# A change to a kernel

A Trainium2 kernel in Tile. Each change is traced through the code before it is run; then its result is given, and at the end why.

## The inputs

From the reference program:

~~~python
kernel_name = 'mk_hybrid_d1_jaxref_r4_7a97df'
~~~

The reference program's inputs, by name, type and shape:

~~~text
L0_attn_a_x: float32 [8, 512, 256]
L0_attn_a_c_attn_w: float32 [768, 256]
L0_attn_a_c_attn_b: float32 [768]
L0_attn_a_q2l_w: float32 [32, 16]
L0_attn_a_q2l_b: float32 [32]
L0_attn_a_kv2l_w: float32 [32, 16]
L0_attn_a_kv2l_b: float32 [32]
L0_attn_a_l2o_w: float32 [16, 32]
L0_attn_a_l2o_b: float32 [16]
L0_attn_a_wqk_w: float32 [32, 32]
L0_attn_a_wqk_b: float32 [32]
L0_attn_a_cproj_w: float32 [256, 256]
L0_attn_a_cproj_b: float32 [256]
L0_attn_b_gamma: float32 [256]
L0_attn_b_beta: float32 [256]
L0_attn_b_in_w: float32 [256, 1024]
L0_attn_b_conv_w: float32 [512, 4]
L0_attn_b_conv_b: float32 [512]
L0_attn_b_xproj_w: float32 [512, 96]
L0_attn_b_dt_w: float32 [64, 512]
L0_attn_b_dt_b: float32 [512]
L0_attn_b_A_log: float32 [512, 16]
L0_attn_b_D_skip: float32 [512]
L0_attn_b_conv_w_b: float32 [512, 4]
L0_attn_b_conv_b_b: float32 [512]
L0_attn_b_xproj_w_b: float32 [512, 96]
L0_attn_b_dt_w_b: float32 [64, 512]
L0_attn_b_dt_b_b: float32 [512]
L0_attn_b_A_log_b: float32 [512, 16]
L0_attn_b_D_skip_b: float32 [512]
L0_attn_b_merge_w: float32 [1024, 512]
L0_attn_b_out_w: float32 [512, 256]
L0_ffn_w_gate: float32 [704, 256]
L0_ffn_w_up: float32 [704, 256]
L0_ffn_w_down: float32 [256, 704]
~~~

## The kernel

This version passes the check below. Parts that the changes do not touch are left out, as marked.

~~~python
from contextlib import ExitStack
import numpy as np
import concourse.bass as bass
import concourse.tile as tile
from concourse import mybir
from concourse._compat import with_exitstack
F32 = mybir.dt.float32
FPR = mybir.dt.float32r
BF16 = mybir.dt.bfloat16
I32 = mybir.dt.int32
AF = mybir.ActivationFunctionType
ALU = mybir.AluOpType
AX = mybir.AxisListType
P = 128
T = 512
C = 256
NT = T // P
NH = 16
HD = 16
LAT = 32
INNER = 512
ND = INNER // P
NS = 16
DTR = 64
FF = 704
HF = FF // 2
NEG = -1.0e30
_PRE = "L0_attn_a_", "L0_attn_b_", "L0_ffn_"
def shape_constants():
# ... lines 30 to 33 left out
    cos = np.tile(cos.T, (4, 1))
    sin = np.tile(sin.T, (4, 1))
# ... lines 36 to 39 left out
    lo = np.where(p[None, :] < p[:, None], NEG, 0.0).astype(np.float32)
# ... lines 41 to 52 left out
def tile_hybrid(ctx: ExitStack, tc: tile.TileContext, w: dict, consts: bass.AP, out: bass.AP):
    nc = tc.nc
    V, S, G, PE = nc.vector, nc.scalar, nc.gpsimd, nc.tensor
    x_in = w["x"]
    B = x_in.shape[0]
    _, offs = shape_constants()
    cp = ctx.enter_context(tc.tile_pool(name="cp", bufs=1))
    wk = ctx.enter_context(tc.tile_pool(name="wk", bufs=2))
    ps = ctx.enter_context(tc.tile_pool(name="ps", bufs=4, space=bass.MemoryType.PSUM))
    dr = ctx.enter_context(tc.tile_pool(name="dr", bufs=2, space=bass.MemoryType.DRAM))
    cnt = [0]
    TB = 5
    TC = 6
    NH4 = 3
    NKS = 1
    def const(shape, dt, tag):
        return cp.tile(shape, dt, tag=tag, name=tag)
    def work(shape, dt, tag, bufs=2):
        cnt[0] += 1
        return wk.tile(shape, dt, tag=tag, name=f"{tag}_{cnt[0]}", bufs=bufs)
    BANKS = {"pa": 2, "pb": 3, "pp": 1, "y0": 1, "y1": 1}
    def psum(tag="pb"):
        cnt[0] += 1
        return ps.tile([P, 512], F32, tag=tag, name=f"{tag}_{cnt[0]}", bufs=BANKS[tag])
    def mm(o, L, R, start=True, stop=True, **kw):
        if isinstance(L, tuple):
            PE.matmul(o, L[0], R[0], start=start, stop=False, **kw)
            PE.matmul(o, L[0], R[1], start=False, stop=False, **kw)
            PE.matmul(o, L[1], R[0], start=False, stop=stop, **kw)
        else:
            PE.matmul(o, L, R, start=start, stop=stop, **kw)
# ... lines 84 to 88 left out
    def cview(n):
        o, k = offs[n]
        return cst[:, o : o + k]
# ... lines 92 to 94 left out
    idb = const([P, P], BF16, "idb")
    upb = const([P, P], BF16, "upb")
    lob = const([P, P], BF16, "lob")
# ... lines 98 to 100 left out
    ones = work([P, P], F32, "hff", 2)
# ... lines 102 to 104 left out
    def transpose(o, i, n=None):
        k = i.shape[0]
        PE.transpose(o, i, ident[:k, :k])
    def split_rows(dst, row, n):
        hl = work([1, 2, 512], FPR, "h", NH4)
        S.copy(hl[:, 0, :n], row)
        V.tensor_tensor(hl[:, 1, :n], row, hl[:, 0, :n].bitcast(F32), ALU.subtract)
        nc.sync.dma_start(dst[0:1, :n].bitcast(F32), hl[:, 0, :n].bitcast(F32))
        nc.sync.dma_start(dst[1:2, :n].bitcast(F32), hl[:, 1, :n].bitcast(F32))
    wv = [const([P, 2, 256], FPR, f"wv{i}") for i in range(2)]
    wcp = const([P, 2, 256], F32, "wcp")
    bf2 = const([2, C], FPR, "bf2")
    bcol = const([P, 4, 4], F32, "bcol")
    wqk_d = dr.tile([4, 4, P, 2, 2, P], F32, tag="wqkd", name="wqk_d", bufs=1)
    win_d = dr.tile([8, P, 2, P], F32, tag="wind", name="win_d", bufs=1)
    wqkT = const([P, P], F32, "wqkT")
    wqkb = const([P, 1], F32, "wqkb")
    VW = HD + 1
    vs = const([P, NT, NH * VW + 16], F32, "vs")
    G.memset(vs, 1.0)
    ksts = [const([98, 4, T], FPR, f"kst{i}") for i in range(NKS)]
    for kst in ksts:
        V.tensor_copy(kst[96:98, :, :], ones[96:98, 0:1, None].to_broadcast([2, 4, T]))
    def prep_attention():
        caw = work([P, 6, C], F32, "u", 2)
        nc.sync.dma_start(caw, w["c_attn_w"].rearrange("(a p) c -> p a c", p=P))
# ... lines 131 to 152 left out
        for h in range(4):
            s = slice(h * LAT, (h + 1) * LAT)
            nc.sync.dma_start(lbc[s, 0:1], w["q2l_b"].rearrange("(d o) -> d o", o=1), allow_slow_non_contiguous=True)
            nc.sync.dma_start(lbc[s, 1:2], w["kv2l_b"].rearrange("(d o) -> d o", o=1), allow_slow_non_contiguous=True)
        cpb = work([1, C], F32, "tmp", TB)
        nc.sync.dma_start(cpb, w["cproj_b"].rearrange("(o d) -> o d", o=1))
        isq = float(np.float32(LAT) ** np.float32(-0.5))
        V.tensor_scalar(wqkb, wqkb, isq, None, ALU.mult)
        V.tensor_scalar(wqr, wqr, isq, None, ALU.mult)
        def blockdiag(dst, src, mask, n, k):
            V.tensor_tensor(
                dst.rearrange("p (h k) -> p h k", h=n),
                src[:, None, :].to_broadcast([P, n, k]),
                mask[:, :, None].to_broadcast([P, n, k]),
                ALU.mult,
            )
# ... lines 169 to 182 left out
        blockdiag(bdm, msb, m8, 8, HD)
        for half in range(2):
            for q, (bd, base) in enumerate(((bdq, 0), (bdk, 2))):
                st = [work([P, 2, 2, 2, P], FPR, "h", NH4) for _ in range(2)]
                for ct in range(2):
                    o = psum()
                    PE.matmul(o[:, :256], caw[:, base + half, ct * P : (ct + 1) * P], bd, start=True, stop=True)
                    og = o[:, :256].rearrange("p (g l) -> p g l", g=2)
                    oe = og.rearrange("p g (l two) -> p g l two", two=2)
                    wr = work([P, 2, P], F32, "tmp", TB)
                    we = wr.rearrange("p g (l two) -> p g l two", two=2)
                    V.tensor_scalar(we[:, :, :, 0], oe[:, :, :, 1], -1.0, None, ALU.mult)
                    V.tensor_copy(we[:, :, :, 1], oe[:, :, :, 0])
                    for r, src in ((0, og), (1, wr)):
                        S.copy(st[r][:, :, 0, ct, :], src)
                        V.tensor_tensor(st[r][:, :, 1, ct, :], src, st[r][:, :, 0, ct, :].bitcast(F32), ALU.subtract)
                for r in range(2):
                    for g in range(2):
                        nc.sync.dma_start(wqk_d[2 * q + r, half * 2 + g], st[r][:, g].bitcast(F32))
            for ct in range(2):
                o = psum()
                PE.matmul(o[:, :P], caw[:, 4 + half, ct * P : (ct + 1) * P], bdm, start=True, stop=True)
                hs = slice(half * P, (half + 1) * P)
                S.copy(wv[0][:, ct, hs], o[:, :P])
                V.tensor_tensor(wv[1][:, ct, hs], o[:, :P], wv[0][:, ct, hs].bitcast(F32), ALU.subtract)
        for q, (bd, base) in enumerate(((bdq, 0), (bdk, 2))):
            for g in range(4):
                o = psum()
                PE.matmul(o[:, 0:1], bd[:, (g % 2) * P : (g % 2 + 1) * P], cab[:, base + g // 2 : base + g // 2 + 1],
                          start=True, stop=True)
                V.tensor_tensor(bcol[:, 2 * q, g : g + 1], o[:, 0:1], lbc[:, q : q + 1], ALU.add)
# ... lines 214 to 218 left out
        for ct in range(2):
# ... lines 220 to 228 left out
        for half in range(2):
# ... lines 230 to 233 left out
        for half in range(2):
# ... lines 235 to 237 left out
        split_rows(bf2, row[:, :C], C)
    def newton_rsqrt(dst, v, n, th):
        q = work([P, n], F32, "nrq" + th, 2)
        V.tensor_scalar(dst.bitcast(I32), v.bitcast(I32), -0.5, 1597463007.0, ALU.mult, ALU.add)
        for _ in range(3):
# ... lines 243 to 245 left out
            V.tensor_tensor(dst, dst, q, ALU.mult)
    def layernorm(dst, src, th=""):
        st = work([P, NT, 6], F32, "lnst" + th, 2)
        mv = work([P, NT, 2], F32, "lnmv" + th, 2)
        for i in range(NT):
            V.bn_stats(st[:, i, :], src[:, i, :])
        for i in range(NT):
            V.bn_aggr(mv[:, i, :], st[:, i, :])
        ve = work([P, NT], F32, "lnve" + th, 2)
        r = work([P, NT], F32, "lnr" + th, 2)
        V.tensor_scalar(ve, mv[:, :, 1], 1e-5, None, ALU.add)
        newton_rsqrt(r, ve, NT, th)
        nm = work([P, NT], F32, "lnnm" + th, 2)
        V.tensor_tensor(nm, mv[:, :, 0], r, ALU.mult)
        V.tensor_scalar(nm, nm, -1.0, None, ALU.mult)
        for i in range(NT):
            S.activation(dst[:, i, :], src[:, i, :], AF.Identity, bias=nm[:, i : i + 1], scale=r[:, i : i + 1])
    def token_transpose(dst, src, lo=None, tag="pb"):
        for ct in range(2):
            o = psum(tag)
            for i in range(NT):
                transpose(o[:, i * P : (i + 1) * P], src[:, i, ct * P : (ct + 1) * P])
            S.copy(dst[:, ct, :], o)
            if lo is not None:
                V.tensor_tensor(lo[:, ct, :], o, dst[:, ct, :].bitcast(F32), ALU.subtract)
    def attention(b, scr):
        xn = work([P, NT, C], F32, "xn", 1)
        nc.sync.dma_start(xn, x_in[b].rearrange("(a p) c -> p a c", p=P))
        layernorm(xn, xn)
        yield
        xT = [work([P, 2, T], FPR, "xT", 1), work([P, 2, T], FPR, "xTl", 1)]
        token_transpose(xT[0], xn, xT[1], "pa")
        for i in range(NT):
            o = psum("pa")
            ti = slice(i * P, (i + 1) * P)
            for ct in range(2):
                mm(o[:, :C], (xT[0][:, ct, ti], xT[1][:, ct, ti]), (wv[0][:, ct, :], wv[1][:, ct, :]), start=(ct == 0), stop=(ct == 1))
            S.copy(vs[:, i, : NH * VW].rearrange("p (h d) -> p h d", h=NH)[:, :, :HD],
                   o[:, :C].rearrange("p (h d) -> p h d", h=NH))
        y = work([P, NT, NH, HD], F32, "xn", 1)
        yield
        for g in range(4):
            yield from attention_group(b, g, xT, y)
        for i in range(NT):
            yf = y[:, i].rearrange("p h d -> p (h d)")
            o = psum("pa")
            for ct in range(2):
                transpose(o[:, ct * P : (ct + 1) * P], yf[:, ct * P : (ct + 1) * P])
            yT = work([P, 2, P], F32, "yT", 2)
            S.copy(yT.rearrange("p a t -> p (a t)"), o[:, :C])
            o = psum("pa")
            for ct in range(2):
                mm(o[:, :C], yT[:, ct, :], wcp[:, ct, :], start=(ct == 0), stop=False)
            PE.matmul(o[:, :C], onesr, bf2[:, :C], start=False, stop=True)
            xr = work([P, C], F32, "yT", 2)
            nc.sync.dma_start(xr, x_in[b, i * P : (i + 1) * P, :])
            V.tensor_tensor(xr, o[:, :C], xr, ALU.add)
            nc.sync.dma_start(scr["x1"][i * P : (i + 1) * P, :], xr)
            yield
    def roped(xT, g, q):
        ts_ = []
        for r, tab in ((0, cos_t), (1, sin_t)):
            wp = work([P, 2, 2, P], FPR, "wp", 2)
            nc.sync.dma_start(wp.bitcast(F32), wqk_d[2 * q + r, g])
            o = psum("pa")
            for ct in range(2):
                mm(o, (wp[:, 0, ct, :], wp[:, 1, ct, :]), (xT[0][:, ct, :], xT[1][:, ct, :]), start=(ct == 0), stop=(ct == 1))
            t = work([P, T], F32, "tmp", TB)
            V.scalar_tensor_tensor(t, o, bcol[:, 2 * q + r, g : g + 1], tab, ALU.add, ALU.mult)
            ts_.append(t)
        G.tensor_tensor(ts_[0], ts_[0], ts_[1], ALU.add)
        return ts_[0]
    def stack(dst, hl, order, g):
        cnt[0] += 1
        d = dr.tile([4, LAT, 2, T], F32, tag="hld", name=f"hld_{cnt[0]}", bufs=4)
        nc.sync.dma_start(d.rearrange("h l a t -> (h l) a t"), hl.bitcast(F32))
        for r, k in enumerate(order):
            nc.sync.dma_start(dst[r * LAT : (r + 1) * LAT, :, :].bitcast(F32), d[:, :, k, :].rearrange("h l t -> l h t"))
    def attention_group(b, g, xT, y):
        k = roped(xT, g, 1)
        kst = ksts[g % NKS]
        qst = work([98, 4, T], FPR, "qst", NKS)
        hl = work([P, 2, T], FPR, "hl", 1)
        S.copy(hl[:, 0, :], k)
        G.tensor_tensor(hl[:, 1, :], k, hl[:, 0, :].bitcast(F32), ALU.subtract)
        stack(kst, hl, (0, 0, 1), g)
        yield
        q = roped(xT, g, 0)
        o = psum("pa")
        PE.matmul(o, wqkT, q, start=True, stop=True)
        hl = work([P, 2, T], FPR, "hl", 1)
        S.activation(hl[:, 0, :], o, AF.Identity, bias=wqkb[:, 0:1])
        V.scalar_tensor_tensor(hl[:, 1, :], o, wqkb[:, 0:1], hl[:, 0, :].bitcast(F32), ALU.add, ALU.subtract)
        stack(qst, hl, (0, 1, 0), g)
        yield
        M = work([P, 4, NT], F32, "mx", 2)
        def scores(o, j, qt):
            n = (qt + 1) * P
            PE.matmul(o[:, :n], qst[:96, j, qt * P : (qt + 1) * P], kst[:96, j, :n], start=True, stop=False)
            PE.matmul(o[:, qt * P : n], idb, upb, start=False, stop=True)
            V.tensor_reduce(M[:, j, qt : qt + 1], o[:, :n], AX.X, ALU.max, negate=True)
        for j in range(4):
            for qt in range(NT - 1, -1, -1):
                scores(psum("pa"), j, qt)
            yield
        o = psum("pa")
        transpose(o[:16, :P], M.rearrange("p a h -> p (a h)"))
        mhl = work([16, 2, P], FPR, "yT", 2)
        S.copy(mhl[:, 0, :], o[:16, :P])
        V.tensor_tensor(mhl[:, 1, :], o[:16, :P], mhl[:, 0, :].bitcast(F32), ALU.subtract)
        cnt[0] += 1
        md = dr.tile([2, 4, NT, P], F32, tag="md", name=f"md_{cnt[0]}", bufs=4)
        nc.sync.dma_start(md.rearrange("a h q p -> (h q) a p"), mhl.bitcast(F32))
        nc.sync.dma_start(qst[96:98, :, :].bitcast(F32), md.rearrange("a h q p -> a h (q p)"))
        yield
        po = psum("pa")
        for kt in range(NT):
            pts = []
            n = (NT - kt) * P
            for j in range(4):
                o = psum("pa")
                PE.matmul(o[:, :n], kst[:, j, kt * P : (kt + 1) * P], qst[:, j, kt * P :], start=True, stop=False)
                PE.matmul(o[:, :P], idb, lob, start=False, stop=True)
                pt = work([P, T], F32, "pt", 4)
                S.activation(pt[:, :n], o[:, :n], AF.Exp)
                pts.append(pt)
            for j in range(4):
                h = g * 4 + j
                PE.matmul(
                    po[j * 32 : (j + 1) * 32, kt * P :], vs[:, kt, h * VW : h * VW + 32], pts[j][:, :n],
                    start=(kt == 0), stop=(kt == NT - 1), tile_position=(0, j * 32),
                )
            yield
        osb = work([P, T], F32, "tmp", TB)
        S.copy(osb, po)
        o = psum("pa")
        for i in range(NT):
            transpose(o[:, i * P : (i + 1) * P], osb[:, i * P : (i + 1) * P])
        o4 = o.rearrange("p (i h d) -> p i h d", i=NT, h=4)
        rd = work([P, NT, 4, 1], F32, "rd", 2)
        V.reciprocal(rd, o4[:, :, :, HD : HD + 1])
        V.tensor_tensor(y[:, :, g * 4 : (g + 1) * 4, :], o4[:, :, :, :HD], rd.to_broadcast([P, NT, 4, HD]), ALU.mult)
    def fp4(dst, src, n, tag, twice=False, pp=P):
        nb = n // 16
        eng = G
        mx = work([P, FF // 16], F32, "qmx", 2)[:pp, :nb]
        s3 = src.rearrange("p (b k) -> p b k", k=16)
        V.tensor_reduce(mx, s3, AX.X, ALU.max, apply_absolute_value=True)
        ns = work([P, FF // 16], F32, "qns", 2)[:pp, :nb]
        V.tensor_scalar(ns, mx, -1.0 / 6.0, -2e-12 if twice else -1e-12, ALU.mult, ALU.min)
        rs = work([P, FF // 16], F32, "qrs", 2)[:pp, :nb]
        V.reciprocal(rs, ns)
        V.tensor_scalar(rs, rs, 1.0 - 2.0**-23, None, ALU.mult)
        v = work([P, FF], F32, "qv", 2)[:pp, :n]
        a = work([P, FF], F32, "qa", 1)[:pp, :n]
        eng.tensor_tensor(v.rearrange("p (b k) -> p b k", k=16), s3, rs[:, :, None].to_broadcast([pp, nb, 16]), ALU.mult)
        V.tensor_scalar(a.bitcast(I32), v.bitcast(I32), 0x7F800000, None, ALU.bitwise_and)
        V.tensor_scalar(a, a, 1.0, 1.5 * 2.0**22, ALU.max, ALU.mult)
        V.tensor_tensor(v, a, v, ALU.add)
        V.tensor_tensor(v, v, a, ALU.subtract)
        eng.tensor_tensor(dst.rearrange("p (b k) -> p b k", k=16), v.rearrange("p (b k) -> p b k", k=16),
                          ns[:, :, None].to_broadcast([pp, nb, 16]), ALU.mult)
    wgu = const([P, 2, 2, FF], F32, "wgu")
    wdn = const([P, 6, C], F32, "wdn")
    def prep_ffn():
        for k, nm in enumerate(("w_gate", "w_up")):
            for hb in range(2):
                st = work([88, 2, 2, C], F32, "h", NH4)
                nc.sync.dma_start(
                    st.rearrange("p a e c -> p (a e) c"),
                    w[nm][hb * HF : (hb + 1) * HF, :].rearrange("(a p) c -> p a c", p=88),
                )
                for a in range(2):
                    sa = st[:, a].rearrange("p e c -> p (e c)")
                    fp4(sa, sa, 2 * C, "qw", pp=88)
                q = st.rearrange("p a e c -> p (a e c)")
                for ct in range(2):
                    o = psum()
                    for a in range(4):
                        transpose(o[:, a * 88 : (a + 1) * 88], q[:, a * C + ct * P : a * C + (ct + 1) * P])
                    S.copy(wgu[:, ct, k, hb * HF : (hb + 1) * HF], o[:, :HF])
        for a in range(2):
            q = work([P, FF], F32, "hff", 2)
            nc.sync.dma_start(q, w["w_down"][a * P : (a + 1) * P, :])
            fp4(q, q, FF, "qw")
            for half in range(2):
                o = psum()
                for k in range(3):
                    kt = half * 3 + k
                    n = min(P, FF - kt * P)
                    transpose(o[:n, k * P : (k + 1) * P], q[:, kt * P : kt * P + n])
                for k in range(3):
                    kt = half * 3 + k
                    n = min(P, FF - kt * P)
                    S.copy(wdn[:n, kt, a * P : (a + 1) * P], o[:n, k * P : (k + 1) * P])
    def ffn(src, dst):
        xn = work([P, NT, C], F32, "fxn", 1)
# ... lines 443 to 445 left out
        for i in range(0, NT, 2):
            sl = xn[:, i : i + 2, :].rearrange("p a c -> p (a c)")
            fp4(sl, sl, 2 * C, "qx")
            yield
        xT = work([P, 2, T], F32, "fxT", 1)
        token_transpose(xT, xn)
        hs_ = {}
        for i in range(NT + 1):
# ... lines 454 to 473 left out
            for lo_, hi_ in ((0, 4), (4, 6)):
# ... lines 475 to 478 left out
                if lo_ == 0:
                    S.copy(hT[:, 0:4, :].rearrange("p a t -> p (a t)"), o)
                else:
                    S.copy(hT[:, 4, :], o[:, :P])
                    S.copy(hT[:64, 5, :], o[:64, P : 2 * P])
            xr = work([P, C], F32, "xrf", 2)
            nc.sync.dma_start(xr, src[i * P : (i + 1) * P, :])
            o = psum()
            for kt in range(6):
                n = min(P, FF - kt * P)
                mm(o[:, :C], hT[:n, kt, :], wdn[:n, kt, :], start=(kt == 0), stop=(kt == 5))
            V.scalar_tensor_tensor(xr, o[:, :C], 0.5, xr, ALU.mult, ALU.add)
# ... lines 491 to 494 left out
    wout_d = dr.tile([P, ND, C], F32, tag="woutd", name="wout_d", bufs=1)
    wxp_d = dr.tile([2, P, ND, 96], F32, tag="wxpd", name="wxp_d", bufs=1)
# ... lines 497 to 500 left out
    NA = 2
    TH = T // 2
# ... lines 503 to 509 left out
    G.memset(dbt, 1.0)
    def prep_mamba():
        gb = work([P, 2, 2], F32, "gb", 1)
        nc.sync.dma_start(gb[:, 0, :], w["gamma"].rearrange("(a p) -> p a", p=P), allow_slow_non_contiguous=True)
        nc.sync.dma_start(gb[:, 1, :], w["beta"].rearrange("(a p) -> p a", p=P), allow_slow_non_contiguous=True)
        o = psum()
        win = work([P, 2, 2 * INNER], F32, "dt", 2)
        nc.sync.dma_start(win, w["in_w"].rearrange("(a p) n -> p a n", p=P))
        for m in range(8):
            for ct in range(2):
                PE.matmul(o[:, m : m + 1], win[:, ct, m * P : (m + 1) * P], gb[:, 1, ct : ct + 1],
                          start=(ct == 0), stop=(ct == 1))
        V.tensor_copy(bin_, o[:, :8])
        V.tensor_scalar(binh, bin_, 0.5, None, ALU.mult)
        for ct in range(2):
            V.tensor_scalar(win[:, ct, :], win[:, ct, :], gb[:, 0, ct : ct + 1], None, ALU.mult)
        nc.sync.dma_start(win_d.rearrange("m p a n -> p a m n"), win.rearrange("p a (m n) -> p a m n", m=8))
        wout = work([P, ND, C], F32, "h", NH4)
        nc.sync.dma_start(wout, w["out_w"].rearrange("(a p) n -> p a n", p=P))
        V.tensor_scalar(wout, wout, 0.5, None, ALU.mult)
        nc.sync.dma_start(wout_d, wout)
        for d, sx in enumerate(("", "_b")):
            wxp = work([P, ND, 96], F32, "tmpA", 3)
            nc.sync.dma_start(wxp, w["xproj_w" + sx].rearrange("(a p) n -> p a n", p=P))
            V.tensor_scalar(wxp, wxp, 0.5, None, ALU.mult)
            V.tensor_scalar(wxp[:, :, DTR : DTR + NS], wxp[:, :, DTR : DTR + NS], 0.5, None, ALU.mult)
            nc.sync.dma_start(wxp_d[d], wxp)
            nc.sync.dma_start(Aneg[:, d], w["A_log" + sx].rearrange("(a p) n -> p a n", p=P))
            nc.sync.dma_start(Dh[:, d, :], w["D_skip" + sx].rearrange("(a p) -> p a", p=P), allow_slow_non_contiguous=True)
            nc.sync.dma_start(cw[:, d], w["conv_w" + sx].rearrange("(a p) k -> p a k", p=P))
            nc.sync.dma_start(cb[:, d, :], w["conv_b" + sx].rearrange("(a p) -> p a", p=P), allow_slow_non_contiguous=True)
        S.activation(Aneg, Aneg, AF.Exp)
        V.tensor_scalar(Aneg, Aneg, -1.0, None, ALU.mult)
        V.tensor_scalar(Dh, Dh, 0.5, None, ALU.mult)
    def conv(d, m, xs, dst):
        def tap(k):
            o = k if d == 0 else 6 - k
            return xs[:, o : o + T]
        acc = work([P, T], F32, "tmpB", TC)
        S.activation(acc, tap(3), AF.Identity, bias=cb[:, d, m : m + 1], scale=cw[:, d, m, 3:4])
        for k in range(3):
            V.scalar_tensor_tensor(acc, tap(k), cw[:, d, m, k : k + 1], acc, ALU.mult, ALU.add)
        S.activation(dst, acc, AF.Tanh, scale=0.5)
        V.scalar_tensor_tensor(dst, dst, 1.0, acc, ALU.add, ALU.mult)
    def mamba_pre(src, scr):
        xn = work([P, NT, C], F32, "fxn", 1)
        nc.sync.dma_start(xn, src.rearrange("(a p) c -> p a c", p=P))
        layernorm(xn, xn, "f")
        for i in range(NT):
            xr = work([P, C], F32, "xrf", 2)
            nc.sync.dma_start(xr, src[i * P : (i + 1) * P, :])
            G.tensor_tensor(xr, xr, xn[:, i, :], ALU.add)
            nc.sync.dma_start(scr["x3"][i * P : (i + 1) * P, :], xr)
        yield
        layernorm(xn, xn, "f")
        xT = work([P, 2, T], F32, "fxT", 1)
        token_transpose(xT, xn)
        yield
        for m in range(8):
            wp = work([P, 2, P], F32, "xrf", 2)
            nc.sync.dma_start(wp, win_d[m])
            o = psum()
            for ct in range(2):
                mm(o, wp[:, ct, :], xT[:, ct, :], start=(ct == 0), stop=(ct == 1))
            if m < ND:
                xs = xsb[m % 2]
# ... lines 576 to 582 left out
            else:
# ... lines 584 to 587 left out
                V.scalar_tensor_tensor(zb, th, 1.0, zb, ALU.add, ALU.mult)
                nc.sync.dma_start(scr["sz"][m - ND], zb)
                yield
    def merge(scr):
        gt = []
        for mp in range(2):
            mg = [psum() for _ in range(2)]
            for kt in range(8):
                wp = work([P, 2 * P], F32, "tmpB", TC)
                nc.sync.dma_start(wp, w["merge_w"][kt * P : (kt + 1) * P, mp * 2 * P : (mp + 1) * 2 * P])
                yp = work([P, T], F32, "tmpB", TC)
                nc.sync.dma_start(yp, scr["y"][kt])
                for e in range(2):
                    mm(mg[e], wp[:, e * P : (e + 1) * P], yp, start=(kt == 0), stop=(kt == 7))
            for e in range(2):
                sz = work([P, T], F32, "tmpB", TC)
                nc.sync.dma_start(sz, scr["sz"][2 * mp + e])
                V.tensor_tensor(sz, mg[e], sz, ALU.mult)
                gt.append(sz)
            yield
        wout = work([P, ND, C], F32, "fxT", 1)
        nc.sync.dma_start(wout, wout_d)
        for i in range(NT):
            o = psum()
            xr = work([P, C], F32, "xrf", 2)
            nc.sync.dma_start(xr, scr["x3"][i * P : (i + 1) * P, :])
            for kt in range(ND):
                mm(o[:, :C], gt[kt][:, i * P : (i + 1) * P], wout[:, kt, :], start=(kt == 0), stop=(kt == ND - 1))
            V.tensor_tensor(xr, o[:, :C], xr, ALU.add)
            nc.sync.dma_start(scr["x4"][i * P : (i + 1) * P, :], xr)
            yield
    def ssm_prep(b, d, scr):
        u = work([P, ND, T], F32, "u", 2)
        nc.sync.dma_start(u, scr["xc"][4 * d : 4 * d + 4].rearrange("m p t -> p m t"))
        sx = ("", "_b")[d]
        wxp = work([P, ND, 96], F32, "tmpA", 3)
        nc.sync.dma_start(wxp, wxp_d[d])
        wdt = work([DTR + 1, INNER], F32, "tmpA", 3)
        nc.sync.dma_start(wdt[:DTR, :], w["dt_w" + sx])
        nc.sync.dma_start(wdt[DTR : DTR + 1, :], w["dt_b" + sx].rearrange("(o n) -> o n", o=1))
        o = psum("pp")
        for m in range(ND):
            mm(o[:96, :], wxp[:, m, :], u[:, m, :], start=(m == 0), stop=(m == ND - 1))
        S.copy(dbt[:DTR, :], o[:DTR, :])
        bc = work([32, T], F32, "tmpA", 3)
        S.copy(bc, o[DTR:96, :])
        bcd = dr.tile([NS, 2, T], F32, tag="bcd", name=f"bcd_{b}_{d}", bufs=3)
        nc.sync.dma_start(bcd.rearrange("n k t -> k n t"), bc)
        dt = work([P, ND, T], F32, "dt", 2)
        prep[(b, d)] = dt, u, bcd
        for m in range(ND):
            o = psum("pp")
            PE.matmul(o, wdt[:, m * P : (m + 1) * P], dbt, start=True, stop=True)
            ex = work([P, T], F32, "tmpA", 3)
            lg = work([P, T], F32, "tmpA", 3)
# ... lines 643 to 651 left out
            yield
    def ssm(b, d, scr):
        dt, u, bcd = prep[(b, d)]
        lo, z = (1, 0) if d == 0 else (0, TH)
# ... lines 656 to 703 left out
    def scratch(b):
        def d(n, shape):
            return dr.tile(shape, F32, tag="s" + n, name=f"s{n}_{b}", bufs=5)
        return {"x1": d("x1", [T, C]), "x2": d("x2", [T, C]), "x3": d("x3", [T, C]), "x4": d("x4", [T, C]),
                "xc": d("xc", [8, P, T]), "sz": d("sz", [4, P, T]), "y": d("y", [8, P, T])}
    def thread_a(b):
        if b < B:
            scrs[b] = scratch(b)
            yield from attention(b, scrs[b])
    def thread_b(done, new):
        if 0 <= done < B:
            yield from merge(scrs[done])
            yield from ffn(scrs[done]["x4"], out[done])
        if new < B:
            if new == 0:
                prep_ffn()
            yield from ffn(scrs[new]["x1"], scrs[new]["x2"])
            if new == 0:
                prep_mamba()
            yield from mamba_pre(scrs[new]["x2"], scrs[new])
    def interleave(*gens):
        runs = []
        for n, g in gens:
            runs.append([0.0, n, g])
        tot = max(n for n, _ in gens)
        for r in range(tot):
            for run in runs:
                run[0] += run[1] / tot
                while run[0] >= 1.0 - 1e-9:
                    run[0] -= 1.0
                    next(run[2], None)
            yield
        for run in runs:
            for _ in run[2]:
                yield
    def thread_s(b):
        for d in range(2):
            nb, nd = (b, 1) if d == 0 else (b + 1, 0)
            nxt = ssm_prep(nb, nd, scrs[nb]) if nb < B else iter(())
            for k, _ in enumerate(ssm(b, d, scrs[b])):
                if k >= PREP_AT and k % 2 == 0:
                    next(nxt, None)
                yield
            for _ in nxt:
                pass
    NA_, NB_, NS_ = 54, 110, 64
    PREP_AT = 14
    prep = {}
    prep_attention()
    scrs = {}
    for _ in thread_a(0):
        pass
    for _ in interleave((NA_, thread_a(1)), (NB_ // 2, thread_b(-1, 0))):
        pass
    for _ in ssm_prep(0, 0, scrs[0]):
        pass
    for _ in interleave((NA_, thread_a(2)), (NB_ // 2, thread_b(-1, 1))):
        pass
    for b in range(B):
        for _ in interleave((NS_, thread_s(b)), (NA_, thread_a(b + 3)), (NB_, thread_b(b - 1, b + 2))):
            pass
    for _ in thread_b(B - 1, B):
        pass
_A = ["x", "c_attn_w", "c_attn_b", "q2l_w", "q2l_b", "kv2l_w", "kv2l_b", "l2o_w", "l2o_b", "wqk_w", "wqk_b", "cproj_w", "cproj_b"]
_M = ["gamma", "beta", "in_w", "conv_w", "conv_b", "xproj_w", "dt_w", "dt_b", "A_log", "D_skip", "conv_w_b", "conv_b_b",
      "xproj_w_b", "dt_w_b", "dt_b_b", "A_log_b", "D_skip_b", "merge_w", "out_w"]
_F = ["w_gate", "w_up", "w_down"]
_INS = [("L0_attn_a_" + n, n) for n in _A] + [("L0_attn_b_" + n, n) for n in _M] + [("L0_ffn_" + n, n) for n in _F]
def kernel(**inputs):
# ... lines 773 to 779 left out
    for full, short in _INS:
        a = _np.ascontiguousarray(inputs[full])
        arrays[f"in_{short}"] = a
        args[short] = nc.dram_tensor(f"in_{short}", a.shape, _mybir.dt.from_np(a.dtype), kind="ExternalInput").ap()
    ct, _ = shape_constants()
    arrays["consts"] = ct
    cst = nc.dram_tensor("consts", ct.shape, _mybir.dt.from_np(ct.dtype), kind="ExternalInput").ap()
    shape = arrays["in_x"].shape
    out = nc.dram_tensor("out_0", shape, _mybir.dt.from_np(_np.dtype("float32")), kind="ExternalOutput").ap()
# ... lines 789 to 793 left out
~~~

## The check

Each version is built for the chip and then run in the instruction-level simulator with its race detector on. The run must end, and the outputs must be finite and agree with the reference within bounds. A version can fail by a data race, a semaphore race, a deadlock, NaN or inf, wrong values, a read of memory that it has not written, or a refusal by the build. The simulator fills memory that was never written with NaN and refuses most reads of bytes that still belong to an earlier tile. Tile gives a tile its slot at its first write; tiles of one tag take their slots in the order in which the code first writes them, while other ready work may be reordered; a deadlock over slots is found when the kernel is built. The race detector takes semaphore waits and drains, with what follows from them, as order. Queue order serves between TensorE's matmuls and transposes, except in the row-tile case below; on another engine it does not order a compute instruction's write after an earlier compute instruction's read, whatever the distance. It also counts as data races, when nothing orders them, two engines on one PSUM bank and 32-partition quadrant, reads included; two matmuls from different row tiles of one tiling mode into one bank and quadrant; and two Pool instructions in which different Q7 cores both read or both write the same 16 partitions, the cores being counted from each operand's start partition. A wait on an engine's compute instruction covers its earlier compute instructions. Most reads of SBUF or PSUM bytes last written under another tensor's name are refused, padding included.

## Change 1, to the kernel above

~~~diff
--- before.py
+++ after.py
@@ -1,3 +1,4 @@
+import itertools
 from contextlib import ExitStack
 import numpy as np
 import concourse.bass as bass
@@ -61,16 +62,16 @@
     ps = ctx.enter_context(tc.tile_pool(name="ps", bufs=4, space=bass.MemoryType.PSUM))
     dr = ctx.enter_context(tc.tile_pool(name="dr", bufs=2, space=bass.MemoryType.DRAM))
     cnt = [0]
-    TB = 5
+    TB = 4
     TC = 6
+    XB = 3
     NH4 = 3
-    NKS = 1
     def const(shape, dt, tag):
         return cp.tile(shape, dt, tag=tag, name=tag)
     def work(shape, dt, tag, bufs=2):
         cnt[0] += 1
         return wk.tile(shape, dt, tag=tag, name=f"{tag}_{cnt[0]}", bufs=bufs)
-    BANKS = {"pa": 2, "pb": 3, "pp": 1, "y0": 1, "y1": 1}
+    BANKS = {"pa": 2, "po": 1, "pb": 3, "y0": 1, "y1": 1}
     def psum(tag="pb"):
         cnt[0] += 1
         return ps.tile([P, 512], F32, tag=tag, name=f"{tag}_{cnt[0]}", bufs=BANKS[tag])
@@ -111,20 +112,20 @@
         V.tensor_tensor(hl[:, 1, :n], row, hl[:, 0, :n].bitcast(F32), ALU.subtract)
         nc.sync.dma_start(dst[0:1, :n].bitcast(F32), hl[:, 0, :n].bitcast(F32))
         nc.sync.dma_start(dst[1:2, :n].bitcast(F32), hl[:, 1, :n].bitcast(F32))
-    wv = [const([P, 2, 256], FPR, f"wv{i}") for i in range(2)]
+    wv = const([P, 2, 256], F32, "wv")
     wcp = const([P, 2, 256], F32, "wcp")
     bf2 = const([2, C], FPR, "bf2")
     bcol = const([P, 4, 4], F32, "bcol")
-    wqk_d = dr.tile([4, 4, P, 2, 2, P], F32, tag="wqkd", name="wqk_d", bufs=1)
+    wqk_d = dr.tile([2, 4, P, 2, 2, P], F32, tag="wqkd", name="wqk_d", bufs=1)
     win_d = dr.tile([8, P, 2, P], F32, tag="wind", name="win_d", bufs=1)
     wqkT = const([P, P], F32, "wqkT")
     wqkb = const([P, 1], F32, "wqkb")
     VW = HD + 1
     vs = const([P, NT, NH * VW + 16], F32, "vs")
     G.memset(vs, 1.0)
-    ksts = [const([98, 4, T], FPR, f"kst{i}") for i in range(NKS)]
+    ksts = [const([98, 2, T], FPR, f"kst{i}") for i in range(2)]
     for kst in ksts:
-        V.tensor_copy(kst[96:98, :, :], ones[96:98, 0:1, None].to_broadcast([2, 4, T]))
+        V.tensor_copy(kst[96:98, :, :], ones[96:98, 0:1, None].to_broadcast([2, 2, T]))
     def prep_attention():
         caw = work([P, 6, C], F32, "u", 2)
         nc.sync.dma_start(caw, w["c_attn_w"].rearrange("(a p) c -> p a c", p=P))
@@ -154,7 +155,7 @@
             s = slice(h * LAT, (h + 1) * LAT)
             nc.sync.dma_start(lbc[s, 0:1], w["q2l_b"].rearrange("(d o) -> d o", o=1), allow_slow_non_contiguous=True)
             nc.sync.dma_start(lbc[s, 1:2], w["kv2l_b"].rearrange("(d o) -> d o", o=1), allow_slow_non_contiguous=True)
-        cpb = work([1, C], F32, "tmp", TB)
+        cpb = work([1, C], F32, "yT", 2)
         nc.sync.dma_start(cpb, w["cproj_b"].rearrange("(o d) -> o d", o=1))
         isq = float(np.float32(LAT) ** np.float32(-0.5))
         V.tensor_scalar(wqkb, wqkb, isq, None, ALU.mult)
@@ -183,28 +184,22 @@
         blockdiag(bdm, msb, m8, 8, HD)
         for half in range(2):
             for q, (bd, base) in enumerate(((bdq, 0), (bdk, 2))):
-                st = [work([P, 2, 2, 2, P], FPR, "h", NH4) for _ in range(2)]
+                st = work([P, 2, 2, 2, P], F32, "h", NH4)
                 for ct in range(2):
                     o = psum()
                     PE.matmul(o[:, :256], caw[:, base + half, ct * P : (ct + 1) * P], bd, start=True, stop=True)
                     og = o[:, :256].rearrange("p (g l) -> p g l", g=2)
                     oe = og.rearrange("p g (l two) -> p g l two", two=2)
-                    wr = work([P, 2, P], F32, "tmp", TB)
-                    we = wr.rearrange("p g (l two) -> p g l two", two=2)
+                    we = st[:, :, 1, ct, :].rearrange("p g (l two) -> p g l two", two=2)
+                    S.copy(st[:, :, 0, ct, :], og)
                     V.tensor_scalar(we[:, :, :, 0], oe[:, :, :, 1], -1.0, None, ALU.mult)
                     V.tensor_copy(we[:, :, :, 1], oe[:, :, :, 0])
-                    for r, src in ((0, og), (1, wr)):
-                        S.copy(st[r][:, :, 0, ct, :], src)
-                        V.tensor_tensor(st[r][:, :, 1, ct, :], src, st[r][:, :, 0, ct, :].bitcast(F32), ALU.subtract)
-                for r in range(2):
-                    for g in range(2):
-                        nc.sync.dma_start(wqk_d[2 * q + r, half * 2 + g], st[r][:, g].bitcast(F32))
+                for g in range(2):
+                    nc.sync.dma_start(wqk_d[q, half * 2 + g], st[:, g])
             for ct in range(2):
                 o = psum()
                 PE.matmul(o[:, :P], caw[:, 4 + half, ct * P : (ct + 1) * P], bdm, start=True, stop=True)
-                hs = slice(half * P, (half + 1) * P)
-                S.copy(wv[0][:, ct, hs], o[:, :P])
-                V.tensor_tensor(wv[1][:, ct, hs], o[:, :P], wv[0][:, ct, hs].bitcast(F32), ALU.subtract)
+                S.copy(wv[:, ct, half * P : (half + 1) * P], o[:, :P])
         for q, (bd, base) in enumerate(((bdq, 0), (bdk, 2))):
             for g in range(4):
                 o = psum()
@@ -260,32 +255,45 @@
         V.tensor_scalar(nm, nm, -1.0, None, ALU.mult)
         for i in range(NT):
             S.activation(dst[:, i, :], src[:, i, :], AF.Identity, bias=nm[:, i : i + 1], scale=r[:, i : i + 1])
-    def token_transpose(dst, src, lo=None, tag="pb"):
+    def token_transpose(dst, src, tag="pb"):
         for ct in range(2):
             o = psum(tag)
             for i in range(NT):
                 transpose(o[:, i * P : (i + 1) * P], src[:, i, ct * P : (ct + 1) * P])
             S.copy(dst[:, ct, :], o)
-            if lo is not None:
-                V.tensor_tensor(lo[:, ct, :], o, dst[:, ct, :].bitcast(F32), ALU.subtract)
     def attention(b, scr):
         xn = work([P, NT, C], F32, "xn", 1)
         nc.sync.dma_start(xn, x_in[b].rearrange("(a p) c -> p a c", p=P))
         layernorm(xn, xn)
         yield
-        xT = [work([P, 2, T], FPR, "xT", 1), work([P, 2, T], FPR, "xTl", 1)]
-        token_transpose(xT[0], xn, xT[1], "pa")
+        xT = work([P, 2, T], F32, "xT", 1)
+        token_transpose(xT, xn, "pa")
+        yield
+        lat = yield from latents(xT, 0)
         for i in range(NT):
             o = psum("pa")
-            ti = slice(i * P, (i + 1) * P)
             for ct in range(2):
-                mm(o[:, :C], (xT[0][:, ct, ti], xT[1][:, ct, ti]), (wv[0][:, ct, :], wv[1][:, ct, :]), start=(ct == 0), stop=(ct == 1))
+                mm(o[:, :C], xT[:, ct, i * P : (i + 1) * P], wv[:, ct, :], start=(ct == 0), stop=(ct == 1))
             S.copy(vs[:, i, : NH * VW].rearrange("p (h d) -> p h d", h=NH)[:, :, :HD],
                    o[:, :C].rearrange("p (h d) -> p h d", h=NH))
         y = work([P, NT, NH, HD], F32, "xn", 1)
         yield
         for g in range(4):
-            yield from attention_group(b, g, xT, y)
+            ahead = latents(xT, g + 1) if g < 3 else iter(())
+            nxt = None
+            for k, _ in enumerate(heads(g, lat, y)):
+                if k % 2 == 0:
+                    try:
+                        next(ahead)
+                    except StopIteration as e:
+                        nxt = e.value or nxt
+                yield
+            while nxt is None and g < 3:
+                try:
+                    next(ahead)
+                except StopIteration as e:
+                    nxt = e.value
+            lat = nxt
         for i in range(NT):
             yf = y[:, i].rearrange("p h d -> p (h d)")
             o = psum("pa")
@@ -303,88 +311,95 @@
             nc.sync.dma_start(scr["x1"][i * P : (i + 1) * P, :], xr)
             yield
     def roped(xT, g, q):
+        wp = work([P, 2, 2, P], F32, "wp", 2)
+        nc.sync.dma_start(wp, wqk_d[q, g])
         ts_ = []
         for r, tab in ((0, cos_t), (1, sin_t)):
-            wp = work([P, 2, 2, P], FPR, "wp", 2)
-            nc.sync.dma_start(wp.bitcast(F32), wqk_d[2 * q + r, g])
             o = psum("pa")
             for ct in range(2):
-                mm(o, (wp[:, 0, ct, :], wp[:, 1, ct, :]), (xT[0][:, ct, :], xT[1][:, ct, :]), start=(ct == 0), stop=(ct == 1))
+                mm(o, wp[:, r, ct, :], xT[:, ct, :], start=(ct == 0), stop=(ct == 1))
             t = work([P, T], F32, "tmp", TB)
             V.scalar_tensor_tensor(t, o, bcol[:, 2 * q + r, g : g + 1], tab, ALU.add, ALU.mult)
             ts_.append(t)
         G.tensor_tensor(ts_[0], ts_[0], ts_[1], ALU.add)
         return ts_[0]
-    def stack(dst, hl, order, g):
+    def spill(hl, order):
         cnt[0] += 1
-        d = dr.tile([4, LAT, 2, T], F32, tag="hld", name=f"hld_{cnt[0]}", bufs=4)
-        nc.sync.dma_start(d.rearrange("h l a t -> (h l) a t"), hl.bitcast(F32))
+        d = dr.tile([3, LAT, 4, T], F32, tag="hld", name=f"hld_{cnt[0]}", bufs=6)
         for r, k in enumerate(order):
-            nc.sync.dma_start(dst[r * LAT : (r + 1) * LAT, :, :].bitcast(F32), d[:, :, k, :].rearrange("h l t -> l h t"))
-    def attention_group(b, g, xT, y):
+            nc.sync.dma_start(d[r].rearrange("l h t -> h l t"), hl[:, k, :].bitcast(F32))
+        return d
+    def latents(xT, g):
         k = roped(xT, g, 1)
-        kst = ksts[g % NKS]
-        qst = work([98, 4, T], FPR, "qst", NKS)
+        yield
         hl = work([P, 2, T], FPR, "hl", 1)
         S.copy(hl[:, 0, :], k)
         G.tensor_tensor(hl[:, 1, :], k, hl[:, 0, :].bitcast(F32), ALU.subtract)
-        stack(kst, hl, (0, 0, 1), g)
+        kd = spill(hl, (0, 0, 1))
         yield
         q = roped(xT, g, 0)
+        yield
         o = psum("pa")
         PE.matmul(o, wqkT, q, start=True, stop=True)
         hl = work([P, 2, T], FPR, "hl", 1)
         S.activation(hl[:, 0, :], o, AF.Identity, bias=wqkb[:, 0:1])
         V.scalar_tensor_tensor(hl[:, 1, :], o, wqkb[:, 0:1], hl[:, 0, :].bitcast(F32), ALU.add, ALU.subtract)
-        stack(qst, hl, (0, 1, 0), g)
-        yield
-        M = work([P, 4, NT], F32, "mx", 2)
-        def scores(o, j, qt):
-            n = (qt + 1) * P
-            PE.matmul(o[:, :n], qst[:96, j, qt * P : (qt + 1) * P], kst[:96, j, :n], start=True, stop=False)
-            PE.matmul(o[:, qt * P : n], idb, upb, start=False, stop=True)
-            V.tensor_reduce(M[:, j, qt : qt + 1], o[:, :n], AX.X, ALU.max, negate=True)
-        for j in range(4):
-            for qt in range(NT - 1, -1, -1):
-                scores(psum("pa"), j, qt)
+        qd = spill(hl, (0, 1, 0))
+        yield
+        return kd, qd
+    def heads(g, lat, y):
+        qst = [work([98, 2, T], FPR, f"qst{pr}", 1) for pr in range(2)]
+        for pr in range(2):
+            kst = ksts[pr]
+            for dst, d in ((kst, lat[0]), (qst[pr], lat[1])):
+                nc.sync.dma_start(dst[:96].bitcast(F32), d[:, :, 2 * pr : 2 * pr + 2, :].rearrange("r l h t -> (r l) h t"))
+            M = work([P, 2, NT], F32, "mx", 2)
+            for j in range(2):
+                for qt in range(NT - 1, -1, -1):
+                    o = psum("pa")
+                    n = (qt + 1) * P
+                    PE.matmul(o[:, :n], qst[pr][:96, j, qt * P : (qt + 1) * P], kst[:96, j, :n], start=True, stop=False)
+                    PE.matmul(o[:, qt * P : n], idb, upb, start=False, stop=True)
+                    V.tensor_reduce(M[:, j, qt : qt + 1], o[:, :n], AX.X, ALU.max, negate=True)
+                yield
+            o = psum("pa")
+            transpose(o[:8, :P], M.rearrange("p a h -> p (a h)"))
+            mhl = work([8, 2, P], FPR, "yT", 2)
+            S.copy(mhl[:, 0, :], o[:8, :P])
+            V.tensor_tensor(mhl[:, 1, :], o[:8, :P], mhl[:, 0, :].bitcast(F32), ALU.subtract)
+            cnt[0] += 1
+            md = dr.tile([2, 2, NT, P], F32, tag="md", name=f"md_{cnt[0]}", bufs=4)
+            nc.sync.dma_start(md.rearrange("a h q p -> (h q) a p"), mhl.bitcast(F32))
+            nc.sync.dma_start(qst[pr][96:98, :, :].bitcast(F32), md.rearrange("a h q p -> a h (q p)"))
             yield
-        o = psum("pa")
-        transpose(o[:16, :P], M.rearrange("p a h -> p (a h)"))
-        mhl = work([16, 2, P], FPR, "yT", 2)
-        S.copy(mhl[:, 0, :], o[:16, :P])
-        V.tensor_tensor(mhl[:, 1, :], o[:16, :P], mhl[:, 0, :].bitcast(F32), ALU.subtract)
-        cnt[0] += 1
-        md = dr.tile([2, 4, NT, P], F32, tag="md", name=f"md_{cnt[0]}", bufs=4)
-        nc.sync.dma_start(md.rearrange("a h q p -> (h q) a p"), mhl.bitcast(F32))
-        nc.sync.dma_start(qst[96:98, :, :].bitcast(F32), md.rearrange("a h q p -> a h (q p)"))
-        yield
-        po = psum("pa")
-        for kt in range(NT):
-            pts = []
-            n = (NT - kt) * P
-            for j in range(4):
-                o = psum("pa")
-                PE.matmul(o[:, :n], kst[:, j, kt * P : (kt + 1) * P], qst[:, j, kt * P :], start=True, stop=False)
-                PE.matmul(o[:, :P], idb, lob, start=False, stop=True)
-                pt = work([P, T], F32, "pt", 4)
-                S.activation(pt[:, :n], o[:, :n], AF.Exp)
-                pts.append(pt)
-            for j in range(4):
-                h = g * 4 + j
-                PE.matmul(
-                    po[j * 32 : (j + 1) * 32, kt * P :], vs[:, kt, h * VW : h * VW + 32], pts[j][:, :n],
-                    start=(kt == 0), stop=(kt == NT - 1), tile_position=(0, j * 32),
-                )
-            yield
+        po = psum("po")
+        for pr in range(2):
+            kst = ksts[pr]
+            for kt in range(NT):
+                pts = []
+                n = (NT - kt) * P
+                for j in range(2):
+                    o = psum("pa")
+                    PE.matmul(o[:, :n], kst[:, j, kt * P : (kt + 1) * P], qst[pr][:, j, kt * P :], start=True, stop=False)
+                    PE.matmul(o[:, :P], idb, lob, start=False, stop=True)
+                    pt = work([P, T], F32, "pt", 4)
+                    S.activation(pt[:, :n], o[:, :n], AF.Exp)
+                    pts.append(pt)
+                for j in range(2):
+                    h, c = g * 4 + 2 * pr + j, (2 * pr + j) * 32
+                    PE.matmul(po[c : c + 32, kt * P :], vs[:, kt, h * VW : h * VW + 32], pts[j][:, :n],
+                              start=(kt == 0), stop=(kt == NT - 1), tile_position=(0, c))
+                yield
         osb = work([P, T], F32, "tmp", TB)
         S.copy(osb, po)
-        o = psum("pa")
+        o = psum("po")
         for i in range(NT):
             transpose(o[:, i * P : (i + 1) * P], osb[:, i * P : (i + 1) * P])
         o4 = o.rearrange("p (i h d) -> p i h d", i=NT, h=4)
         rd = work([P, NT, 4, 1], F32, "rd", 2)
         V.reciprocal(rd, o4[:, :, :, HD : HD + 1])
         V.tensor_tensor(y[:, :, g * 4 : (g + 1) * 4, :], o4[:, :, :, :HD], rd.to_broadcast([P, NT, 4, HD]), ALU.mult)
+        yield
     def fp4(dst, src, n, tag, twice=False, pp=P):
         nb = n // 16
         eng = G
@@ -481,7 +496,7 @@
                 else:
                     S.copy(hT[:, 4, :], o[:, :P])
                     S.copy(hT[:64, 5, :], o[:64, P : 2 * P])
-            xr = work([P, C], F32, "xrf", 2)
+            xr = work([P, C], F32, "xrf", XB)
             nc.sync.dma_start(xr, src[i * P : (i + 1) * P, :])
             o = psum()
             for kt in range(6):
@@ -552,21 +567,21 @@
         S.activation(dst, acc, AF.Tanh, scale=0.5)
         V.scalar_tensor_tensor(dst, dst, 1.0, acc, ALU.add, ALU.mult)
     def mamba_pre(src, scr):
-        xn = work([P, NT, C], F32, "fxn", 1)
+        xn = work([P, NT, C], F32, "mxn", 1)
         nc.sync.dma_start(xn, src.rearrange("(a p) c -> p a c", p=P))
-        layernorm(xn, xn, "f")
+        layernorm(xn, xn, "m")
         for i in range(NT):
-            xr = work([P, C], F32, "xrf", 2)
+            xr = work([P, C], F32, "xrf", XB)
             nc.sync.dma_start(xr, src[i * P : (i + 1) * P, :])
             G.tensor_tensor(xr, xr, xn[:, i, :], ALU.add)
             nc.sync.dma_start(scr["x3"][i * P : (i + 1) * P, :], xr)
         yield
-        layernorm(xn, xn, "f")
-        xT = work([P, 2, T], F32, "fxT", 1)
+        layernorm(xn, xn, "m")
+        xT = work([P, 2, T], F32, "mxT", 1)
         token_transpose(xT, xn)
         yield
         for m in range(8):
-            wp = work([P, 2, P], F32, "xrf", 2)
+            wp = work([P, 2, P], F32, "xrf", XB)
             nc.sync.dma_start(wp, win_d[m])
             o = psum()
             for ct in range(2):
@@ -589,33 +604,40 @@
                 nc.sync.dma_start(scr["sz"][m - ND], zb)
                 yield
     def merge(scr):
-        gt = []
-        for mp in range(2):
-            mg = [psum() for _ in range(2)]
-            for kt in range(8):
-                wp = work([P, 2 * P], F32, "tmpB", TC)
-                nc.sync.dma_start(wp, w["merge_w"][kt * P : (kt + 1) * P, mp * 2 * P : (mp + 1) * 2 * P])
-                yp = work([P, T], F32, "tmpB", TC)
-                nc.sync.dma_start(yp, scr["y"][kt])
-                for e in range(2):
-                    mm(mg[e], wp[:, e * P : (e + 1) * P], yp, start=(kt == 0), stop=(kt == 7))
-            for e in range(2):
-                sz = work([P, T], F32, "tmpB", TC)
-                nc.sync.dma_start(sz, scr["sz"][2 * mp + e])
-                V.tensor_tensor(sz, mg[e], sz, ALU.mult)
+        for th in range(2):
+            tr = slice(th * TH, (th + 1) * TH)
+            gt = []
+            for mp in range(2):
+                mg = psum()
+                for k2 in range(0, 8, 2):
+                    wp = work([P, 2, 2 * P], F32, "tmpB", TC)
+                    nc.sync.dma_start(wp, w["merge_w"][k2 * P : (k2 + 2) * P, mp * 2 * P : (mp + 1) * 2 * P].rearrange("(a p) n -> p a n", p=P))
+                    yp = work([P, 2, TH], F32, "tmpB", TC)
+                    nc.sync.dma_start(yp, scr["y"][k2 : k2 + 2, :, tr].rearrange("m p t -> p m t"))
+                    for a in range(2):
+                        for e in range(2):
+                            mm(mg[:, e * TH : (e + 1) * TH], wp[:, a, e * P : (e + 1) * P], yp[:, a, :],
+                               start=(k2 + a == 0 and e == 0), stop=(k2 + a == 7 and e == 1))
+                    yield
+                sz = work([P, 2, TH], F32, "tmpB", TC)
+                nc.sync.dma_start(sz, scr["sz"][2 * mp : 2 * mp + 2, :, tr].rearrange("m p t -> p m t"))
+                V.tensor_tensor(sz.rearrange("p m t -> p (m t)"), mg, sz.rearrange("p m t -> p (m t)"), ALU.mult)
                 gt.append(sz)
-            yield
-        wout = work([P, ND, C], F32, "fxT", 1)
-        nc.sync.dma_start(wout, wout_d)
-        for i in range(NT):
-            o = psum()
-            xr = work([P, C], F32, "xrf", 2)
-            nc.sync.dma_start(xr, scr["x3"][i * P : (i + 1) * P, :])
-            for kt in range(ND):
-                mm(o[:, :C], gt[kt][:, i * P : (i + 1) * P], wout[:, kt, :], start=(kt == 0), stop=(kt == ND - 1))
-            V.tensor_tensor(xr, o[:, :C], xr, ALU.add)
-            nc.sync.dma_start(scr["x4"][i * P : (i + 1) * P, :], xr)
-            yield
+            wo = []
+            for a in range(2):
+                wo.append(work([P, 2, C], F32, "tmpB", TC))
+                nc.sync.dma_start(wo[a], wout_d[:, 2 * a : 2 * a + 2, :])
+            for i in range(2):
+                o = psum()
+                xr = work([P, C], F32, "xrf", XB)
+                rows = slice((2 * th + i) * P, (2 * th + i + 1) * P)
+                nc.sync.dma_start(xr, scr["x3"][rows, :])
+                for kt in range(ND):
+                    mm(o[:, :C], gt[kt // 2][:, kt % 2, i * P : (i + 1) * P], wo[kt // 2][:, kt % 2, :],
+                       start=(kt == 0), stop=(kt == ND - 1))
+                V.tensor_tensor(xr, o[:, :C], xr, ALU.add)
+                nc.sync.dma_start(scr["x4"][rows, :], xr)
+                yield
     def ssm_prep(b, d, scr):
         u = work([P, ND, T], F32, "u", 2)
         nc.sync.dma_start(u, scr["xc"][4 * d : 4 * d + 4].rearrange("m p t -> p m t"))
@@ -625,7 +647,7 @@
         wdt = work([DTR + 1, INNER], F32, "tmpA", 3)
         nc.sync.dma_start(wdt[:DTR, :], w["dt_w" + sx])
         nc.sync.dma_start(wdt[DTR : DTR + 1, :], w["dt_b" + sx].rearrange("(o n) -> o n", o=1))
-        o = psum("pp")
+        o = psum("pb")
         for m in range(ND):
             mm(o[:96, :], wxp[:, m, :], u[:, m, :], start=(m == 0), stop=(m == ND - 1))
         S.copy(dbt[:DTR, :], o[:DTR, :])
@@ -636,7 +658,7 @@
         dt = work([P, ND, T], F32, "dt", 2)
         prep[(b, d)] = dt, u, bcd
         for m in range(ND):
-            o = psum("pp")
+            o = psum("pb")
             PE.matmul(o, wdt[:, m * P : (m + 1) * P], dbt, start=True, stop=True)
             ex = work([P, T], F32, "tmpA", 3)
             lg = work([P, T], F32, "tmpA", 3)
@@ -710,17 +732,21 @@
         if b < B:
             scrs[b] = scratch(b)
             yield from attention(b, scrs[b])
+    def both(*gens):
+        gens = list(gens)
+        while gens:
+            for g in list(gens):
+                try:
+                    next(g)
+                except StopIteration:
+                    gens.remove(g)
+                else:
+                    yield
     def thread_b(done, new):
-        if 0 <= done < B:
-            yield from merge(scrs[done])
-            yield from ffn(scrs[done]["x4"], out[done])
-        if new < B:
-            if new == 0:
-                prep_ffn()
-            yield from ffn(scrs[new]["x1"], scrs[new]["x2"])
-            if new == 0:
-                prep_mamba()
-            yield from mamba_pre(scrs[new]["x2"], scrs[new])
+        d, n = 0 <= done < B, new < B
+        yield from both(*([merge(scrs[done])] if d else []), *([ffn(scrs[new]["x1"], scrs[new]["x2"])] if n else []))
+        yield from both(*([ffn(scrs[done]["x4"], out[done])] if d else []),
+                        *([mamba_pre(scrs[new]["x2"], scrs[new])] if n else []))
     def interleave(*gens):
         runs = []
         for n, g in gens:
@@ -746,10 +772,12 @@
                 yield
             for _ in nxt:
                 pass
-    NA_, NB_, NS_ = 54, 110, 64
+    NA_, NB_, NS_ = 80, 90, 64
     PREP_AT = 14
     prep = {}
     prep_attention()
+    prep_ffn()
+    prep_mamba()
     scrs = {}
     for _ in thread_a(0):
         pass
@@ -757,10 +785,12 @@
         pass
     for _ in ssm_prep(0, 0, scrs[0]):
         pass
-    for _ in interleave((NA_, thread_a(2)), (NB_ // 2, thread_b(-1, 1))):
+    first = thread_s(0)
+    for _ in interleave((NS_ // 2, itertools.islice(first, NS_ // 2)), (NA_, thread_a(2)), (NB_ // 2, thread_b(-1, 1))):
         pass
     for b in range(B):
-        for _ in interleave((NS_, thread_s(b)), (NA_, thread_a(b + 3)), (NB_, thread_b(b - 1, b + 2))):
+        s_ = (NS_ // 2, first) if b == 0 else (NS_, thread_s(b))
+        for _ in interleave(s_, (NA_, thread_a(b + 3)), (NB_, thread_b(b - 1, b + 2))):
             pass
     for _ in thread_b(B - 1, B):
         pass
~~~

### Trace

1. Hunks in order.
 - `itertools` import; `TB` 5 to 4, `XB = 3`, `NKS` gone; `BANKS` loses "pp" and gains "po".
 - `wv` becomes one F32 tile, `wqk_d` shrinks to [2,4,...], and two `ksts` of [98,2,T] replace one of [98,4,T]. `cpb` moves to tag "yT".
 - The `prep_attention` weight staging drops its hi/lo split.
 - `token_transpose` loses `lo`. `attention` drives `latents` one group ahead of `heads`. `roped`, `spill`, `latents` and `heads` are rewritten.
 - "xrf" uses XB. `mamba_pre` gets "mxn", "mxT" and layernorm suffix "m".
 - `merge` runs by time halves. `ssm_prep` moves from "pp" to "pb".
 - `both`, a new `thread_b`, preps moved up, and `first` with `islice`.

2. PSUM banks: 2+1+3+1+1 = 8, each [P,512] F32 or 2 KiB. This fits the 8 banks.

3. SBUF growth per partition.
 - Removed: "tmp" 2 KiB, "xTl" 4 KiB, one `wv` 2 KiB.
 - Added: "mxn" 4 KiB, "mxT" 4 KiB, one "xrf" slot 1 KiB, and about 0.5 KiB of small "m" tags.
 - `kst` and `qst` are 8 KiB each before and after.
 - Net is about +1.5 KiB. The full total cannot be formed, because some tiles are in omitted lines. Some risk stays open.

4. Weight staging. `st` [P,2,2,2,P] is indexed p, g, r, ct, l. `S.copy(st[:, :, 0, ct, :], og)` writes r=0, and the two V writes fill even and odd columns of r=1, so every byte is written before `dma_start(wqk_d[q, half * 2 + g], st[:, g])`. `roped` reads `wp[:, r, ct, :]` in the same layout, and `bcol[:, 2 * q + r, ...]` is unchanged. S and V both read `o`; Tile serializes two engines on one bank of one tensor. Both matmul operands are now F32, so precision does not fall.

5. Does `spill` match shapes? The destination `d[r].rearrange("l h t -> h l t")` is [4,32,512] and the source `hl[:, k, :]` is [128,512]. The element order agrees: partition h*32+l goes to (h,l). Rank differs, but `nc.sync.dma_start(bcd.rearrange("n k t -> k n t"), bc)` sends [32,T] into [2,16,T], a transfer of the same form in the version that passes the build. The DRAM side carries the permutation, so SBUF partitions come from dim 0 only.

6. Loading: `d[:, :, 2 * pr : 2 * pr + 2, :].rearrange("r l h t -> (r l) h t")`. The r stride is 32*2048 and the l stride 2048, so they merge to 96 rows, [96,2,512], which equals `dst[:96]`. Orders (0,0,1) for k and (0,1,0) for q give hi·hi + hi·lo + lo·hi. Rows 96:98 of `kst` hold ones; rows 96:98 of `qst[pr]` arrive from `md` before the 98-row matmul. M has 8 columns per pair, so the transpose gives [8,128] and `md` [2,2,NT,P] viewed "(h q) a p" is [8,2,128]. All agree.

7. Does `po` survive two pair passes? Pair 0 writes quadrants 0 and 1 with `start=(kt == 0)`, pair 1 quadrants 2 and 3. The Trainium skill's PSUM page says `first_mm` clears the bank only on the quadrants written, so pair 1's start leaves pair 0's sums. kt=0 covers all 512 columns. The second `psum("po")` waits for `S.copy(osb, po)`, which needs no "po" slot: no cycle.

8. Generator counts. `heads` yields 2·3 + 8 + 1 = 15 times, so `ahead` is stepped at k=0,2,...,14: eight times. `latents` yields 4 times and returns at the fifth step, giving `nxt`; later calls raise StopIteration with None and `e.value or nxt` keeps it. At g=3, `nxt` stays None and the while test is false. `lat` is always a pair when `heads` uses it.

9. Slots in the attention thread. "tmp": `k` lives over a yield, `osb` may coincide, and `roped` adds two at a time; four suffice. "hl" is drained by `spill` within the step. "hld", in the DRAM pool: two tiles for g and two for g+1. "pa": each `o` is consumed before a yield. "mx" and "yT" hold one or two. Each `qst` tag's next tile first writes after the previous `heads` in code order.

10. `merge` accumulation. `start=(k2 + a == 0 and e == 0)`: the first matmul clears the whole bank's bits and writes columns 0:256. The e=1 matmul finds its bits clear and overwrites 256:512; later ones add. Only the last of e=1 has stop. The skill says `last_mm` has no observable effect on hardware, so on a chip the missing stop on e=0 costs nothing. Could e=1 be issued first? Both need the same `wp` and `yp` and both write `mg`, where two TensorE instructions get queue order, and the code order puts e=0 first.

11. `merge` indices. `sz` [P,2,256] flattens to 512 columns, m matching e. For th=1, i=1: rows 384:512, and `gt[kt // 2][:, kt % 2, 128:256]`. `wo` covers 2a..2a+1. Right.

12. "tmpB" in `merge`: gt0, gt1, wo0, wo1 are live at the inner yield, 4 of 6. The old code also held 4 `gt` tiles at its yields. Hidden use of "tmpB" is not guessed at.

13. "pb": `mg` now lives across yields, beside `ffn` and `ssm_prep`. Three slots leave two for in-step work. The printed `ffn` parts use one at a time and `ssm_prep` consumes its first `o` through `S.copy`. Lines 454-473 of `ffn` and 643-651 are left out, so a tile held across a yield there is unknown. This is the largest deadlock risk.

14. `both`: `merge` pairs with `ffn(new)`, then `ffn(done)` with `mamba_pre(new)`. Two `ffn` never overlap, so "fxn" and "fxT" with one slot are safe; `mamba_pre` left those tags. "xrf" users take one tile each per step in printed lines. `x2` is written fully before `mamba_pre` starts, and `x4` before `ffn(done)`.

15. `first`. `ssm_prep(0, 0, ...)` is written before it, and `prep[(0,0)]` exists at its first step. The slice ends at 32 steps; `ssm`'s yield count is hidden, but NS_=64 for two directions suggests 32. `ssm_prep(1,0)` reads `scrs[1]["xc"]`, and `thread_b(-1, 1)` finishes in that same interleave before d=1 goes on. In loop b, scratch indices b-1 to b+3 are five.

16. The preps moved up write `wgu`, `wdn`, `win_d`, `wout_d`, `Aneg` before any reader. They reuse "h", "hff" and "dt" sequentially.

17. Weighing: no printed line shows a fault. The riskiest new access is the half-bank accumulation in `mg`, closed by the single start that clears the whole bank. The remaining risks are pb slots in hidden `ffn` lines and SBUF space. The forecast is a pass.

Verdict before the run: it passes the check (chance of passing: 77 in 100).

### Result

The version passed the check.

## Why change 1 passed

A near version deadlocked:

~~~text
DeadlockException: Deadlock detected!
Tile fxn_2398_9575 (needed by I-9576, InstDMACopy from kernel.py::574) is waiting for a slot of tag 'fxn' of pool 'wk' (bufs=1); all of that tag's slots are held by fxn_2386_9510.
Tile xrf_2449_9815 (needed by I-9816, InstDMACopy from kernel.py::588) is waiting for a slot of tag 'xrf' of pool 'wk' (bufs=4); all of that tag's slots are held by xrf_2405_9611, xrf_2406_9615, xrf_2407_9619, xrf_2408_9623.
Tile h_3468_14468 (needed by I-14469, InstTensorCopy from kernel.py::701) is waiting for a slot of tag 'h' of pool 'wk' (bufs=3); all of that tag's slots are held by h_3420_14274, h_3438_14348, h_3452_14402.
[cut]
~~~

From that version to this one (the hunks that bear on the fault; 10 others are left out):

~~~diff
--- before.py
+++ after.py
@@ -466,5 +463,5 @@
             fp4(sl, sl, 2 * C, "qx")
             yield
-        xT = work([P, 2, T], F32, "fxT", 2)
+        xT = work([P, 2, T], F32, "fxT", 1)
         token_transpose(xT, xn)
         hs_ = {}
@@ -571,7 +568,7 @@
         V.scalar_tensor_tensor(dst, dst, 1.0, acc, ALU.add, ALU.mult)
     def mamba_pre(src, scr):
-        xn = work([P, NT, C], F32, "fxn", 1)
+        xn = work([P, NT, C], F32, "mxn", 1)
         nc.sync.dma_start(xn, src.rearrange("(a p) c -> p a c", p=P))
-        layernorm(xn, xn, "f")
+        layernorm(xn, xn, "m")
         for i in range(NT):
             xr = work([P, C], F32, "xrf", XB)
@@ -580,6 +577,6 @@
             nc.sync.dma_start(scr["x3"][i * P : (i + 1) * P, :], xr)
         yield
-        layernorm(xn, xn, "f")
-        xT = work([P, 2, T], F32, "fxT", 2)
+        layernorm(xn, xn, "m")
+        xT = work([P, 2, T], F32, "mxT", 1)
         token_transpose(xT, xn)
         yield
~~~

The place that could most easily have broken is `both` running `ffn(scrs[done]["x4"], out[done])` beside `mamba_pre`. It holds because `mamba_pre` now writes `xn = work([P, NT, C], F32, "mxn", 1)` and `xT` under "mxT".

In the near version both generators took "fxn" with one slot. The message has `fxn_2398_9575` waiting on `fxn_2386_9510`. The name counter fits: 12 names apart is `ffn`'s xn, 6 layernorm names and 5 from the other interleaved threads. Six layernorm names after 2398, the four held "xrf" tiles 2405 to 2408 are `mamba_pre`'s `xr`, each waiting for its xn.

`ffn` yields after each of two `fp4` calls before `token_transpose(xT, xn)`, while `mamba_pre` reaches its own transposes after one yield. So `mamba_pre`'s "pb" and "fxT" tiles come first in code order. They need its xn, which needs `ffn`'s "fxn" released, which needs `ffn`'s transposes, queued behind them in those tags. The rule is the stated one that tiles of a tag are first written in code order. The message is cut, so the closing "pb"/"fxT" edge is likely, not printed. The "h" wait is likely a consequence. With "mxn", the load of `mamba_pre`'s xn waits for no slot that `ffn` holds.

The message gives "xrf" bufs=4, against XB = 3 here; neither that change nor the left-out hunks were run alone.

On a chip. No chip run of this version is shown, and a pass in the simulator leaves that open.

The trace in hindsight. The forecast was right. Step 14 decided it: two `ffn` never overlap, and `mamba_pre` "left those tags". It did not follow the order of "pb" tiles, which in the near version likely turned the shared tag into a cycle.

Step 14 is false in "one tile each per step": `mamba_pre`'s first step takes NT = 4 "xrf" tiles, against XB = 3; each is freed once its store ends. Step 12 overstates the old `merge`: at its first yield `gt` held 2 tiles, and 4 only from the second yield on.

The recounts of steps 2, 3, 8 and 11 hold: 8 banks, about +1.5 KiB, 15 yields and 8 calls, rows 384:512.

Steps 3, 13 and 15 leaned on left-out lines or a guess. The pass settles the "pb" and SBUF doubts for the build; no run isolates the split of `ssm` at 32 steps.

To carry over. When two generators that ran in turn are interleaved, check every one-slot tag they share, and whether the holder's release needs a tile of another tag that comes later in code order than the waiter's.
